# A change to a kernel

A Trainium2 kernel in raw Bass. Each change is traced through the code before it is run; then its result is given, and at the end why.

## The inputs

From the reference program:

~~~python
kernel_name = 'mk_gnn_resnorm_d1_gnn_r32_35d9a3'
~~~

The reference program's inputs, by name, type and shape:

~~~text
x: float32 [3125, 128]
src: int32 [53125]
dst: int32 [53125]
edge_attr_64: float32 [53125, 64]
L0_gnn_W1: float32 [320, 128]
L0_gnn_b1: float32 [128]
L0_gnn_W2: float32 [128, 128]
L0_gnn_b2: float32 [128]
L0_gnn_Wg: float32 [256, 128]
L0_gnn_bg: float32 [128]
L0_gnn_Wt: float32 [256, 128]
L0_gnn_bt: float32 [128]
L0_gnn_gamma: float32 [128]
L0_gnn_beta: float32 [128]
~~~

## The kernel

This version passes the check below. Parts that the changes do not touch are left out, as marked.

~~~python
from contextlib import ExitStack
import numpy as np
import concourse.bass as bass
from concourse import mybir
ALU = mybir.AluOpType
ACT = mybir.ActivationFunctionType
AX = mybir.AxisListType
F32 = mybir.dt.float32
I32 = mybir.dt.int32
F32R = mybir.dt.float32r
BF16 = mybir.dt.bfloat16
F16 = mybir.dt.float16
U16 = mybir.dt.uint16
P = 128
D = 128
# ... lines 16 to 22 left out
CLOSE = 3
# ... lines 24 to 42 left out
def gnn_kernel(nc, x, xT, src_pt, dst_pt, dst_flat, base_tab, open_tab, efT,
# ... lines 44 to 46 left out
    NB, NT, ITERS = shapes(N, dst_pt.shape[1] * P)
    FINAL = ITERS - 1
# ... lines 49 to 52 left out
    LAST = NB - 1
    LAST_S = 1
    NS = 2
# ... lines 56 to 59 left out
    with ExitStack() as ctx:
        def sb(name, shape, dt=F32):
            return ctx.enter_context(nc.sbuf_tensor(name, shape, dt))
        def ps(name, shape):
            return ctx.enter_context(nc.psum_tensor(name, shape, F32))
        def sem(name):
            return ctx.enter_context(nc.semaphore(name))
# ... lines 67 to 70 left out
        x_all = sb("x_all", [P, NB, D])
# ... lines 72 to 84 left out
        beta_bc = sb("beta_bc", [P, D])
# ... lines 86 to 137 left out
        xb = [sb(f"xb{s}", [P, D]) for s in range(NS)]
# ... lines 139 to 141 left out
        mvs = sb("mvs", [P, 2, 2])
# ... lines 143 to 146 left out
        rstd = sb("rstd", [P, 2])
        mv_one = sb("mv_one", [P, 2])
# ... lines 149 to 152 left out
        mv_out = sb("mv_out", [P, 2])
        rstd_out = sb("rstd_out", [P, 1])
        rstd_pair = sb("rstd_pair", [P, 2])
        mv_end = sb("mv_end", [P, 2])
        rstd_end = sb("rstd_end", [P, 1])
# ... lines 158 to 163 left out
        sgath = sb("sgath", [P, 2, D])
        sh = sb("sh", [P, D])
        shift = sb("shift", [P, 1])
        soh = sb("soh", [P, P])
        pre = [ps(f"pre{j}", [P, GT * D]) for j in range(NG)]
        pagg = [ps(f"pagg{r}", [P, 512]) for r in range(SUMS)]
        pnx = ps("pnx", [P, 512])
        pna = ps("pna", [P, 512])
        pflag = pagg[1]
        pfold = pnx
        pxw = pagg[1]
        psrcb = pna[:, KEPT:KEPT + NQ * P // 2]
        px = [pnx, pre[0]]
        pa = [pna, pre[1]]
        turned = [pnx, pna]
        banks = pre + pagg[0:1]
        XCH = 4
        NCH = -(-NB // XCH)
        STORES = ((0, 3), (3, 5), (5, NCH))
        w1s_in = sem("w1s_in")
        w1d_in = sem("w1d_in")
        xT_in = [sem(f"xT_in{c}") for c in range(NCH)]
        tab_in = sem("tab_in")
        wgt_in = sem("wgt_in")
        b1_in = sem("b1_in")
        bc_in = sem("bc_in")
        src_in = sem("src_in")
        win_in = sem("win_in")
        ones_ready = sem("ones_ready")
        iota_ready = sem("iota_ready")
        tab_mm = sem("tab_mm")
        psrc_sb = sem("psrc_sb")
        pdst_sb = sem("pdst_sb")
        psrc_out = sem("psrc_out")
        pdst_out = sem("pdst_out")
        prep = sem("prep")
        PREP = 21
        BASE_COL = 7
        NODE_P = 4
        ids_ready = sem("ids_ready")
# ... lines 204 to 209 stand in the diff
        bad_mm = sem("bad_mm")
        flag_ready = sem("flag_ready")
        vec_zero = sem("vec_zero")
        half = sem("half")
        fold_mm = sem("fold_mm")
        fold_ready = sem("fold_ready")
        edges_in = [sem(f"edges_in{j}") for j in range(NG)]
        window_in = [sem(f"window_in{j}") for j in range(NG)]
        gath_in = [sem(f"gath_in{j}") for j in range(NG)]
        idx_ready = sem("idx_ready")
        srcf_ready = sem("srcf_ready")
        src16_ready = sem("src16_ready")
        src16_out = sem("src16_out")
        srcb_in = sem("srcb_in")
        srcb_kept = sem("srcb_kept")
        part_ready = [sem(f"part_ready{k}") for k in range(PIECES)]
        rest_ready = sem("rest_ready")
        pick_ready = [sem(f"pick_ready{q}") for q in range(NQ)]
        turn_done = sem("turn_done")
        rowsT_ready = sem("rowsT_ready")
        away_ready = sem("away_ready")
        ohT_ready = sem("ohT_ready")
        cnt_kept = sem("cnt_kept")
        vec_split = sem("vec_split")
        bias_in = sem("bias_in")
        cnt_ready = sem("cnt_ready")
        oh_ready = sem("oh_ready")
        pre_done = [sem(f"pre_done{j}") for j in range(NG)]
        sum_done = sem("sum_done")
        h_ready = sem("h_ready")
        zero_ready = sem("zero_ready")
        agg_done = sem("agg_done")
        sums_kept = sem("sums_kept")
        pair_ready = sem("pair_ready")
        shift_done = sem("shift_done")
        added = sem("added")
        root_ready = sem("root_ready")
        power_ready = sem("power_ready")
        passed = sem("passed")
        blk_in = [sem(f"blk_in{s}") for s in range(NS)]
# ... lines 250 to 256 left out
        chain = [sem(f"chain{s}") for s in range(NS)]
# ... lines 258 to 273 left out
        def first(b):
            return isinstance(b, int) and b == 0
        def in_turn(b):
            return (b, 0, b)
        ENDING = (LAST, LAST_S, 0)
        NEWTON = 3
        AT_MOM1 = 4
        AT_RSTD = AT_MOM1 + 2
        AT_APPLY = AT_RSTD + 2 + 3 * NEWTON
        AT_MOM2 = AT_APPLY + 2
        CHAIN = AT_MOM2 + 2
        CHAIN_ONE = CHAIN + 2 + 2 * NEWTON
        ROOT = 1 + 3 * NEWTON
        CLOSING_2 = (LAST - 2) * CHAIN
        CLOSING_1 = CLOSING_2 + CHAIN - ROOT
        def take_waits(eng):
            eng.sem_inc(passed, 1)
        def near(i, j, d):
            up, jj = divmod(j + d, NG)
            ii = i + up if up else i
            if isinstance(ii, int) and not 0 <= ii < ITERS:
                return None
            return ii, jj
        def out_buffer(b):
            return oblk_end[b - (LAST + 1 - OWN)] if isinstance(b, int) and b > LAST - OWN else oblk
        def closed(i, back=0):
            b = i - (LAG + back)
            return None if isinstance(b, int) and b < 0 else b
        def run_iterations(eng, body, between={}):
# ... lines 303 to 306 left out
            with eng.Fori(LAG + 3, FINAL - 1) as i:
                body(i)
            body(FINAL - 1)
            body(FINAL)
        def is_picked(i, j):
            return j in PICKED and (not isinstance(i, int) or OPENING <= i < FINAL)
        def gathers(i, j):
            return PC if is_picked(i, j) else GT
        def gathered(i, j):
            if j not in PICKED:
                return i * (16 * GT) + 16 * GT
            if isinstance(i, int):
# ... lines 319 to 322 left out
        def load_edges(eng, i, j):
            e0 = (i * TILES + j * GT) * P
            eng.dma_start(dstb[DE:P, j, :],
                          dst_flat[0:1, bass.ds(e0, GT * P)].to_broadcast([WIN, GT * P])).then_inc(edges_in[j], 16)
            eng.dma_start(edge_rows(i)[0:DE, j, :], efT[:, bass.ds(e0, GT * P)]).then_inc(edges_in[j], 16)
        def load_base(eng, i, j):
            return eng.value_load(base_i[0:1, bass.ds(i * NG + j, 1)], min_val=0, max_val=N)
        def out_store(eng, b):
            eng.wait_ge(out_ready, b + 1)
            if isinstance(b, int) and b == LAST:
                eng.dma_start(out[b * P:N, :], out_buffer(b)[0:ROWS_LAST, :]).then_inc(out_done, 16)
            else:
                eng.dma_start(out[bass.ds(b * P, P), :], out_buffer(b)[:, :]).then_inc(out_done, 16)
# ... lines 336 to 341 left out
        def _(sp):
# ... lines 343 to 349 left out
            for j in range(NG):
                base = load_base(sp, 0, j)
                sp.dma_start(xw[:, j, :], xT[:, bass.ds(base, WIN)]).then_inc(xw_in, 16)
# ... lines 353 to 363 left out
            def load_rest():
# ... lines 365 to 367 left out
                sp.dma_start(beta_bc[:, :], beta.to_broadcast([P, D])).then_inc(bc_in, 16)
            def load_sources(i):
                if isinstance(i, int) and i == OPENING:
# ... lines 371 to 374 left out
                sp.dma_start(srcb[:, :], src16_d[bass.ds(i, 1), :].to_broadcast([P, NQ * P])).then_inc(srcb_in, 16)
            def block_load(b, s=0):
# ... lines 377 to 379 left out
                sp.dma_start(xT_blk[s][:, :], xT[:, bass.ds(b * P, P)]).then_inc(sent, 16)
                sp.dma_start(x_all[:, bass.ds(b, 1), :].rearrange("p a f -> p (a f)"),
                             x[bass.ds(b * P, P), :]).then_inc(sent, 16)
            def body(i):
                if first(i):
                    return
                for j in range(NG):
# ... lines 387 to 390 left out
                    if not (isinstance(i, int) and i == 1 and j < AHEAD):
                        load_edges(sp, i, j)
                    if isinstance(i, int) and i == 1 and j == 0:
                        sp.wait_ge(pdst_out, 16 * len(STORES))
                    sp.dma_start(win[DE:P, j, :], pdst_d[bass.ds(base, WIN), :]).then_inc(window_in[j], 16)
                    if j == 1 and closed(i, 1) is not None:
# ... lines 397 to 404 left out
            with sp.If(bad_v == 0):
# ... lines 406 to 409 left out
                block_load(LAST - 1)
                block_load(LAST, LAST_S)
                for b in range(LAST - 3, LAST - 1):
                    out_store(sp, b)
                out_store(sp, LAST - 1)
                out_store(sp, LAST)
            with sp.Else():
                load_rest()
                def load_tile(t):
                    if not isinstance(t, int):
                        sp.wait_ge(g_pre, t)
                    sp.dma_start(sef[:, :], efT[:, bass.ds(t * P, P)]).then_inc(g_ef, 16)
                load_tile(0)
                with sp.Fori(1, NT) as t:
                    load_tile(t)
                loop_blocks(sp, block_load)
            sp.wait_ge(out_done, 16 * NB)
        @block.gpsimd
        def _(pool):
            nc.gpsimd.iota(iota_i[:, :], pattern=[[1, P]], base=0, channel_multiplier=0).then_inc(iota_ready, 1)
            nc.gpsimd.iota(node_i[:, :], pattern=[[0, 1]], base=WIN, channel_multiplier=-1).then_inc(iota_ready, 1)
            pool.wait_ge(src_in, 16)
            for j in range(NG):
                for c in range(GT):
                    nc.gpsimd.indirect_dma_start(
                        out=gath[:, j, c, :], out_offset=None, in_=x,
                        in_offset=bass.IndirectOffsetOnAxis(ap=src_i[:, j * GT + c:j * GT + c + 1], axis=0)
                    ).then_inc(gath_in[j], 16)
            pool.wait_ge(flag_ready, 1)
            bad_v = pool.value_load(flag[0:1, 0:1], min_val=0, max_val=3 * P)
            def body(i):
                if first(i):
                    return
                for j in range(NG):
                    if isinstance(i, int) and i == 1:
                        pool.wait_ge(idx_ready, 1)
                        pool.wait_ge(turn_done, j + 1)
                    else:
                        pool.wait_ge(idx_ready, i * NG + (j + 2 - 2 * NG))
                        pool.wait_ge(sum_done, i * NG + (j + 1 - 2 * NG))
                        take_waits(pool)
                    for c in range(gathers(i, j)):
                        nc.gpsimd.indirect_dma_start(
                            out=gath[:, j, c, :], out_offset=None, in_=psrc_d,
                            in_offset=bass.IndirectOffsetOnAxis(ap=idx[:, j, c:c + 1], axis=0)).then_inc(gath_in[j], 16)
            pool.wait_ge(psrc_out, 16 * len(STORES))
            def root(k, y):
                n = 2 if k < 2 else 1
                nc.gpsimd.tensor_tensor(y, var_eps[k][:, 0:n], power[:, 0:n], ALU.pow).then_inc(root_ready, 1)
            with pool.If(bad_v == 0):
                run_iterations(pool, body)
# ... lines 461 to 473 stand in the diff
                def gather_tile(t):
                    pool.wait_ge(g_idx, t + 1)
                    if not isinstance(t, int):
                        pool.wait_ge(g_sum, t)
                        take_waits(pool)
                    for c, table in enumerate((psrc_d, pdst_d)):
                        nc.gpsimd.indirect_dma_start(
                            out=sgath[:, c, :], out_offset=None, in_=table,
                            in_offset=bass.IndirectOffsetOnAxis(ap=sidx[:, c:c + 1], axis=0)).then_inc(g_gath, 16)
                gather_tile(0)
                with pool.Fori(1, NT) as t:
                    gather_tile(t)
        @block.scalar
        def _(act):
            act.dma_start(src_i[:, :], src_pt).then_inc(src_in, 16)
            act.dma_start(base_i[:, :], base_tab.to_broadcast([P, NBASE])).then_inc(base_in, 16)
            act.dma_start(dst_i[:, :], dst_pt).then_inc(tab_in, 16)
            act.dma_start(open_i[:, :], open_tab.to_broadcast([P, NBASE])).then_inc(tab_in, 16)
            act.wait_ge(ones_ready, 1)
            nc.scalar.activation(sh[:, 0:1], ones[:, 0:1], ACT.Silu).then_inc(half, 1)
            act.wait_ge(src_in, 16)
            nc.scalar.activation(idx[:, :, :], src_i[:, TILES:2 * TILES].rearrange("p (j c) -> p j c", c=GT),
                                 ACT.Copy).then_inc(idx_ready, 1)
            nc.scalar.activation(aggcnt[:, 0, :].rearrange("p (b f) -> p b f", f=P),
                                 ones[:, :].rearrange("p (a f) -> p a f", a=1).to_broadcast([P, NB, P]),
                                 ACT.Copy, scale=0.0).then_inc(zero_ready, 1)
            act.wait_ge(prep, NODE_P)
            nc.scalar.activation(node_ids[:, :, :], iota_f[:, 0:NB].rearrange("p (b a) -> p b a", a=1)
                                 .to_broadcast([P, NB, P]), ACT.Identity, bias=node_p[:, 0:1],
                                 scale=float(P)).then_inc(ids_ready, 1)
            act.wait_ge(xT_in[EDGES_AT], 16)
            for j in range(NG):
                load_edges(act, 0, j)
            def load_weights():
                for dst_ap, src_ap in ((wx[:, 0:D], Wg[0:D, :]), (wx[:, D:2 * D], Wt[0:D, :]),
                                       (wa[:, 0:D], Wg[D:2 * D, :]), (wa[:, D:2 * D], Wt[D:2 * D, :]),
                                       (vec[0:1, 2 * D:3 * D], bg), (vec[0:1, 3 * D:4 * D], bt)):
                    act.dma_start(dst_ap, src_ap).then_inc(wgt_in, 16)
            def halve():
                act.wait_ge(wgt_in, 16 * 8)
                for w in (wx[:, 0:D], wa[:, 0:D], vec[0:1, 2 * D:3 * D]):
# ... lines 515 to 525 left out
            def stage_copy(b, s, m):
                if not first(m):
                    act.wait_ge(node_mm, b)
                nc.scalar.activation(ablk[s][:, :], aggcnt[:, 0, bass.ds(b * P, P)], ACT.Copy).then_inc(ablk_ready, 1)
# ... lines 530 to 539 left out
            def onehot_T(i, j):
                act.wait_ge(edges_in[j], i * 32 + 32)
                nc.scalar.activation(edge_rows(i)[DE:P, j, :], dstb[DE:P, j, :], ACT.Abs,
                                     bias=base_col[DE:P, bass.ds(i * NG + j, 1)]).then_inc(away_ready, 1)
# ... lines 544 to 546 left out
            def next_idx(i, j):
                act.wait_ge(gath_in[j], gathered(i, j))
                nc.scalar.activation(idx[:, j, :], src_i[:, bass.ds(i * TILES + (TILES + j * GT), GT)],
# ... lines 550 to 555 left out
            def keep_sources(i):
                act.wait_ge(srcb_in, i * 16 - 16 * (OPENING - 1))
                if isinstance(i, int) and i == OPENING:
# ... lines 559 to 585 left out
            def body(i):
                for j in range(NG):
                    if not (isinstance(i, int) and (i in (0, FINAL) or i == 1 and j == 0)):
# ... lines 589 to 591 left out
                    if isinstance(i, int) and i == FINAL and j == CLOSE:
                        act.wait_ge(added, i * NG + CLOSE)
                        stage_copy(*in_turn(closed(i)))
                        stage_xg(*in_turn(closed(i)))
                        silu(i, j)
                        keep_sums(i, j)
                        stage_tanh(*in_turn(LAST - 1))
# ... lines 599 to 607 left out
                    if j == 0 and not (isinstance(i, int) and i == 1):
                        onehot_T(*near(i, j, 3))
                    if j == 1 and closed(i, 1) is not None:
                        stage_tanh(*in_turn(closed(i, 1)))
# ... lines 612 to 614 left out
                    if j == 0 and isinstance(i, int) and i == 1:
                        onehot_T(1, 3)
                    if j == 1 and isinstance(i, int) and i == 1:
                        halve()
                    if j == 0 and closed(i, 1) is not None:
                        stage_xg(*in_turn(closed(i, 1)))
                    if j > 0 and near(i, j, 3):
                        onehot_T(*near(i, j, 3))
                    if j == CLOSE and closed(i) is not None:
                        act.wait_ge(added, i * NG + CLOSE)
                        stage_copy(*in_turn(closed(i)))
                    if j == 1 and closed(i, 3) is not None:
                        out_store(act, closed(i, 3))
                    if isinstance(i, int) and i == 2 and j == 1:
# ... lines 629 to 634 left out
            with act.If(bad_v == 0):
# ... lines 636 to 641 left out
                stage_copy(*ENDING)
                stage_xg(*ENDING)
                stage_tanh(*ENDING)
            with act.Else():
# ... lines 646 to 649 left out
                def idx_tile(t):
                    if not isinstance(t, int):
                        act.wait_ge(g_gath, 32 * t)
                    nc.scalar.activation(sidx[:, 0:1], src_i[:, bass.ds(t, 1)], ACT.Copy).then_inc(g_idx_half, 1)
                    nc.scalar.activation(sidx[:, 1:2], dst_i[:, bass.ds(t, 1)], ACT.Copy).then_inc(g_idx, 1)
                    act.wait_ge(g_sum, t + 1)
                    if not isinstance(t, int):
# ... lines 657 to 662 left out
                def stage(b):
                    stage_copy(*in_turn(b))
                    stage_xg(*in_turn(b))
                    stage_tanh(*in_turn(b))
# ... lines 667 to 669 left out
        def _(pe):
# ... lines 671 to 689 left out
            for w, w_in in ((w1s, w1s_in), (w1d, w1d_in)):
                pe.wait_ge(w_in, 16)
                for c in range(NCH):
                    lo, hi = c * XCH, min((c + 1) * XCH, NB)
                    if w is w1s:
# ... lines 695 to 707 left out
                if w is w1s:
# ... lines 709 to 730 left out
            def node_bias(b, s, m):
                if isinstance(b, int):
# ... lines 733 to 737 left out
            def node_agg(b, s, m):
                if isinstance(b, int):
# ... lines 740 to 755 left out
            def open_picks(i, j):
                if isinstance(i, int) and i == OPENING:
# ... lines 758 to 802 left out
            def body(i):
                for j in range(NG):
                    if near(i, j, -1):
                        agg_products(*near(i, j, -1))
                    if j == 0 and closed(i, 1) is not None:
                        node_x(*in_turn(closed(i, 1)))
                        node_bias(*in_turn(closed(i, 1)))
                    if near(i, j, 2) and not first(near(i, j, 2)[0]):
                        pre_products(*near(i, j, 2))
                    if isinstance(i, int) and i == FINAL and j == CLOSE:
                        node_x(*in_turn(LAST - 1))
                        node_x(*ENDING)
                    if near(i, j, -1):
                        shift_sums(*near(i, j, -1))
                    if j == 0 and closed(i, 1) is not None:
# ... lines 818 to 820 left out
                        node_agg(*in_turn(closed(i, 1)))
# ... lines 822 to 825 left out
                    if isinstance(i, int) and i == FINAL and j == CLOSE:
                        idle_products(2, 7)
                    if isinstance(i, int) and i == 1 and j == 2:
                        fold()
            with pe.If(bad_v == 0):
# ... lines 831 to 839 left out
                node_agg(*in_turn(LAST - 1))
                node_bias(*in_turn(LAST - 1))
                agg_products(FINAL, NG - 1)
                shift_sums(FINAL, NG - 1)
                node_agg(*ENDING)
                node_bias(*ENDING)
            with pe.Else():
                pe.wait_ge(pdst_sb, NCH)
                fold()
                def sum_tile(t):
                    pe.wait_ge(g_ef, t * 16 + 16)
                    if not isinstance(t, int):
# ... lines 852 to 864 left out
                def stage(b):
                    node_x(*in_turn(b))
                    node_bias(*in_turn(b))
                    node_agg(*in_turn(b))
                loop_blocks(pe, stage)
        @block.vector
        def _(dve):
# ... lines 872 to 874 left out
            nc.vector.memset(mvs[:, :, :], 1.0).then_inc(prep, 1)
# ... lines 876 to 881 left out
            nc.vector.tensor_scalar(node_p[:, :], node_f[:, :], -1.0, float(WIN + AWAY), ALU.mult, ALU.add).then_inc(prep, 1)
            nc.vector.tensor_scalar(ident[:, :], iota_f[:, :], node_f[:, 0:1], float(WIN), ALU.add,
# ... lines 884 to 891 left out
            nc.vector.tensor_scalar(base_col[:, :], base_f[:, :], -1.0, node_f[:, 0:1], ALU.mult,
                                    ALU.add).then_inc(prep, 1)
            def keep_chunk(n):
# ... lines 895 to 899 left out
                else:
                    b1v = b1_bc[:, :].rearrange("p (a f) -> p a f", a=1).to_broadcast([P, hi - lo, D])
                    nc.vector.tensor_tensor(pst[:, 1, lo:hi, :], bk, b1v, ALU.add).then_inc(pdst_sb, 1)
# ... lines 903 to 924 left out
            nc.vector.tensor_reduce(bad[:, 3:4], bad[:, 0:3], AX.X, ALU.add).then_inc(bad_ready, 1)
# ... lines 926 to 929 left out
            nc.vector.tensor_scalar(src16[:, :], pflag[0:ITERS, P:(1 + NQ) * P], float(AWAY), None,
                                    ALU.add).then_inc(src16_ready, 1)
# ... lines 932 to 937 left out
            nc.vector.tensor_tensor(win[DE:P, :, :], pxw[DE:P, 0:NG * D].rearrange("p (j f) -> p j f", f=D),
                                    b1_bc[DE:P, :].rearrange("p (a f) -> p a f", a=1).to_broadcast([WIN, NG, D]),
                                    ALU.add).then_inc(xw_ready, 1)
            done(5)
            nc.vector.tensor_copy(ident16[:, :], ident[:, :]).then_inc(prep, 1)
            nc.vector.tensor_tensor(pair[:, :], ident[:, 0:WIN], ident[:, WIN:P], ALU.add).then_inc(pair_ready, 1)
            nc.vector.memset(biasw[:, :], 0.0).then_inc(prep, 1)
            for s in range(NS):
                nc.vector.memset(cblk[s][:, :], 0.0).then_inc(prep, 1)
            done(19)
            for row in (HI, LO):
                nc.vector.memset(biasw[row:row + 1, 2 * D:2 * D + 1], 1.0).then_inc(vec_zero, 1)
            for s in range(NS):
                nc.vector.memset(cblk[s][EACH:EACH + PIECES, :], 1.0).then_inc(prep, 1)
            dve.wait_ge(flag_ready, 1)
            bad_v = dve.value_load(flag[0:1, 0:1], min_val=0, max_val=3 * P)
            MAGIC = float(0x5F3759DF - 0x40400000)
            def after(s, m, n, per):
                dve.wait_ge(chain[s], m * per + n)
            def count_rows(b, s, m):
                if not first(m):
                    dve.wait_ge(node_x_mm, b)
                blk = bass.ds(b * P, P)
                nc.vector.tensor_scalar(cblk[s][HI:LO + 1, :], aggcnt[HI:LO + 1, 1, blk], 1.0, None,
                                        ALU.max).then_inc(cnt_ready, 1)
                nc.vector.tensor_scalar(cblk[s][SOME:SOME + PIECES, :], aggcnt[SOME:SOME + PIECES, 1, blk], 0.0, None,
                                        ALU.is_gt).then_inc(cnt_ready, 1)
                dve.wait_ge(cnt_ready, b * 2 + 2)
                nc.vector.scalar_tensor_tensor(out=cblk[s][LO:LO + 1, :], in0=aggcnt[LO:LO + 1, 1, blk], scalar=1.0,
                                               in1=cblk[s][LO:LO + 1, :], op0=ALU.max,
                                               op1=ALU.subtract).then_inc(cblk_ready, 1)
            def split_bias():
                dve.wait_ge(fold_ready, 2)
                nc.vector.tensor_copy(vec_parts[:, 0, :], vec[:, :]).then_inc(vec_split, 1)
                dve.wait_ge(vec_split, 1)
                nc.vector.tensor_tensor(vec_rest[:, :], vec[:, :], vec_parts[:, 0, :],
                                        ALU.subtract).then_inc(vec_split, 1)
                dve.wait_ge(vec_split, 2)
                nc.vector.tensor_copy(vec_parts[:, 1, :], vec_rest[:, :]).then_inc(vec_split, 1)
                dve.wait_ge(vec_split, 3)
                nc.vector.tensor_tensor(vec_parts[:, 2, :], vec_rest[:, :], vec_parts[:, 1, :],
                                        ALU.subtract).then_inc(vec_split, 1)
            def gate_sum(b, s, m, per=CHAIN, less=0):
                dve.wait_ge(xg_ready, b + 1)
                nc.vector.reciprocal(rcp[s][:, :], px[s][:, 2 * D:2 * D + 1]).then_inc(chain[s], 1)
                after(s, m, 1 - less, per)
                dve.wait_ge(node_mm, b + 1)
                if not first(m):
# ... lines 986 to 997 stand in the diff
                xv = x_all[:, bass.ds(b, 1), :].rearrange("p a f -> p (a f)")
                nc.vector.tensor_tensor(diff[s][:, :], xv, th[s][:, D:2 * D], ALU.subtract).then_inc(chain[s], 1)
                if shift:
                    shift_x(b, s, m)
                after(s, m, (2 if shift else 3) - less, per)
                nc.vector.scalar_tensor_tensor(out=mix[s][:, :], in0=th[s][:, 0:D], scalar=1.0, in1=diff[s][:, :],
                                               op0=ALU.add, op1=ALU.mult).then_inc(chain[s], 1)
                after(s, m, AT_MOM1 - less, per)
                nc.vector.scalar_tensor_tensor(out=upd[s][:, :], in0=mix[s][:, :], scalar=0.5,
                                               in1=th[s][:, D:2 * D], op0=ALU.mult, op1=ALU.add).then_inc(upd_ready, 1)
                dve.wait_ge(upd_ready, b + 1)
                nc.vector.bn_stats(stats[s][:, :], upd[s][:, :]).then_inc(chain[s], 1)
                after(s, m, AT_MOM1 + 1 - less, per)
                if not isinstance(b, int):
                    take_waits(dve)
                nc.vector.bn_aggr(mv, stats[s][:, :]).then_inc(chain[s], 1)
            def rsqrt_pair(s, m, per=CHAIN):
                after(s, m, AT_RSTD, per)
                nc.vector.tensor_scalar(nhv[:, :], mvs[:, :, 1], EPS, -0.5, ALU.add, ALU.mult).then_inc(chain[s], 1)
                after(s, m, AT_RSTD + 1, per)
                nc.vector.tensor_scalar(yi[:, :], nhv[:, :].bitcast(I32), -0.5, MAGIC,
                                        ALU.mult, ALU.add).then_inc(chain[s], 1)
                for step in range(NEWTON):
                    y = rstd[:, :] if step else yi[:, :].bitcast(F32)
                    after(s, m, AT_RSTD + 2 + 3 * step, per)
                    nc.vector.tensor_tensor(ysq[:, :], y, y, ALU.mult).then_inc(chain[s], 1)
                    after(s, m, AT_RSTD + 3 + 3 * step, per)
                    nc.vector.tensor_tensor(yst[:, :], ysq[:, :], nhv[:, :], ALU.mult).then_inc(chain[s], 1)
                    after(s, m, AT_RSTD + 4 + 3 * step, per)
                    nc.vector.scalar_tensor_tensor(out=rstd[:, :], in0=yst[:, :], scalar=1.5, in1=y,
                                                   op0=ALU.add, op1=ALU.mult).then_inc(chain[s], 1)
            def add_eps(k, var, s, n):
                after(s, 0, n, CHAIN)
                nc.vector.tensor_scalar(var_eps[k][:, 0:(2 if k < 2 else 1)], var, EPS, None, ALU.add).then_inc(chain[s], 1)
            def scale_in(b, s, m, per=CHAIN, less=0, mean=mvs[:, 0, 0:1]):
# ... lines 1033 to 1042 stand in the diff
                after(s, m, AT_MOM2 + 1 - less, per)
                if not isinstance(b, int):
                    take_waits(dve)
                nc.vector.bn_aggr(mv, stats[s][:, :]).then_inc(chain[s], 1)
            def norm_out(b, s, mv, y):
                if out_buffer(b) is oblk and not first(b):
                    dve.wait_ge(out_done, b * 16)
                nc.vector.tensor_scalar(out_buffer(b)[:, :], ysum[s][:, :], mv, y, ALU.subtract,
                                        ALU.mult).then_inc(out_ready, 1)
            def norm_one(b, s, m, per):
                after(s, m, CHAIN, per)
                nc.vector.tensor_scalar(nhv_one[:, :], mv_one[:, 1:2], EPS, -0.5, ALU.add, ALU.mult).then_inc(chain[s], 1)
                after(s, m, CHAIN + 1, per)
                nc.vector.tensor_scalar(yi_one[:, :], nhv_one[:, :].bitcast(I32), -0.5, MAGIC,
                                        ALU.mult, ALU.add).then_inc(chain[s], 1)
                for step in range(NEWTON):
                    y = rstd_one[:, :] if step else yi_one[:, :].bitcast(F32)
                    after(s, m, CHAIN + 2 + 2 * step, per)
                    nc.vector.scalar_tensor_tensor(out=yst_one[:, :], in0=y, scalar=y, in1=nhv_one[:, :],
                                                   op0=ALU.mult, op1=ALU.mult).then_inc(chain[s], 1)
                    after(s, m, CHAIN + 3 + 2 * step, per)
                    nc.vector.scalar_tensor_tensor(out=rstd_one[:, :], in0=yst_one[:, :], scalar=1.5, in1=y,
                                                   op0=ALU.add, op1=ALU.mult).then_inc(chain[s], 1)
                after(s, m, CHAIN_ONE, per)
                norm_out(b, s, mv_one[:, 0:1], rstd_one[:, :])
            def prepare(i, j):
                if not first(i):
                    dve.wait_ge(agg_done, i * NG + (j + 1 - NG))
                i0 = iota_f[:, 0:WIN].rearrange("p (a w) -> p a w", a=1).to_broadcast([P, GT, WIN])
                r0 = (rel[:, bass.ds(i * TILES + j * GT, GT)].rearrange("p (k a) -> p k a", a=1)
                      .to_broadcast([P, GT, WIN]))
                nc.vector.tensor_tensor(onehot[:, j, :, :], i0, r0, ALU.is_equal).then_inc(oh_ready, 1)
            def add_rows(i, j):
                dve.wait_ge(pre_done[j], i + 1)
                dve.wait_ge(gath_in[j], gathered(i, j))
                z = pre[j][:, 0:gathers(i, j) * D].rearrange("p (c f) -> p c f", f=D)
                nc.vector.tensor_tensor(z, z, gath[:, j, 0:gathers(i, j), :], ALU.add).then_inc(sum_done, 1)
            def pick_sources(i, j, lo, hi):
                q = PICKED.index(j)
                dve.wait_ge(srcb_kept, i - (OPENING - 1))
                row = psrcb[:, q * P // 2:(q + 1) * P // 2].bitcast(U16)
                for b0 in range(lo, hi, SPAN):
                    pk = nc.vector.tensor_tensor(pick[q][:, b0:b0 + SPAN, :],
                                                 row.rearrange("p (a e) -> p a e", a=1)
                                                 .to_broadcast([P, SPAN, P]), node_ids[:, b0:b0 + SPAN, :],
                                                 ALU.is_equal)
                if hi == NB:
                    pk.then_inc(pick_ready[q], 1)
            def add_window(i, j, base):
                dve.wait_ge(shift_done, i * NG + (j + 1))
                if not (first(i) and j == 0):
                    dve.wait_ge(added, i * NG + j)
                w = aggcnt[:, :, bass.ds(base, WIN)]
                nc.vector.tensor_tensor(w, w, pagg[j % SUMS][:, D:D + 2 * WIN]
                                        .rearrange("p (a w) -> p a w", w=WIN), ALU.add).then_inc(added, 1)
            def norm_pair(b):
                rsqrt_pair(0, b)
                if not first(b):
                    after(0, b, AT_APPLY, CHAIN)
                    norm_out(b - 1, 0, mvs[:, 1, 0:1], rstd[:, 1:2])
                scale_in(b, 0, b)
                norm_in(b, 0, b)
            def body(i):
# ... lines 1106 to 1111 stand in the diff
                    if back:
                        base = load_base(dve, *back)
                    if near(i, j, 1) and j < CLOSE and not first(i):
                        prepare(*near(i, j, 1))
                    if isinstance(i, int) and i == 1 and j == 1:
                        third_piece(1).then_inc(part_ready[2], 1)
                    if j == 2 and closed(i, 1) is not None and not (isinstance(i, int) and i == FINAL):
                        norm_pair(closed(i, 1))
                    picks = near(i, j, NG) and is_picked(*near(i, j, NG))
                    if picks:
                        pick_sources(*near(i, j, NG), 0, 2 * SPAN)
                    if back:
                        add_window(*back, base)
                    if j == 0 and closed(i, 1) is not None:
                        gate_sum(*in_turn(closed(i, 1)))
                    if j == CLOSE and closed(i) is not None:
                        dve.wait_ge(added, i * NG + CLOSE)
                        count_rows(*in_turn(closed(i)))
                    if picks:
                        pick_sources(*near(i, j, NG), 2 * SPAN, NB)
                    if near(i, j, 1) and j == CLOSE:
                        prepare(*near(i, j, 1))
                    if j == 3 and closed(i, 1) is not None:
                        moments_out(*in_turn(closed(i, 1)), mvs[:, 1, :])
                    if j == 1 and closed(i, 1) is not None and not (isinstance(i, int) and i == FINAL):
                        mix_in(*in_turn(closed(i, 1)))
            def third_piece(k):
                dve.wait_ge(part_ready[1], k + 1)
                end = NB if k else NB // 2
                for b0 in range(k * (NB // 2), end, FEW):
                    few = slice(b0, min(b0 + FEW, end))
                    last = nc.vector.tensor_tensor(parts[:, 2, few, :], rest[:, few, :], parts[:, 1, few, :],
                                                   ALU.subtract)
# ... lines 1145 to 1160 stand in the diff
                gate_sum(*one, less=ROOT)
# ... lines 1162 to 1185 stand in the diff
                norm_out(LAST, LAST_S, mv_one[:, 0:1], rstd_one[:, :])
            with dve.If(bad_v == 0):
                def take_rest(lo, hi):
                    for b0 in range(lo, hi, FEW):
                        few = slice(b0, min(b0 + FEW, hi))
                        last = nc.vector.tensor_tensor(rest[:, few, :], pst[:, 0, few, :], parts[:, 0, few, :],
                                                       ALU.subtract)
                    last.then_inc(rest_ready, 1)
                rows_back(1)
                for j in range(NG):
                    prepare(0, j)
                rows_back(2)
                dve.wait_ge(part_ready[0], 1)
                dve.wait_ge(tab_mm, 2 * NCH)
                take_rest(0, NB // 2)
                rows_back(3)
                take_rest(NB // 2, NB)
                third_piece(0)
                dve.wait_ge(ids_ready, 1)
                dve.wait_ge(zero_ready, 2)
                run_iterations(dve, body, {2: split_bias})
                close_last()
            with dve.Else():
                def sum_tile(t):
                    dve.wait_ge(g_pre, t + 1)
                    dve.wait_ge(g_gath, t * 32 + 32)
                    if not isinstance(t, int):
                        dve.wait_ge(g_h, t)
                    nc.vector.tensor_tensor(pre[1][:, 0:D], pre[0][:, 0:D], sgath[:, 0, :], ALU.add).then_inc(g_sum0, 1)
                    dve.wait_ge(g_sum0, t + 1)
                    nc.vector.tensor_tensor(pre[1][:, 0:D], pre[1][:, 0:D], sgath[:, 1, :], ALU.add).then_inc(g_sum, 1)
                    if not isinstance(t, int):
                        dve.wait_ge(g_oh, t * NB)
                    nc.vector.tensor_copy(shift[:, :], dst_f[:, bass.ds(t, 1)]).then_inc(g_shift, 1)
                    with dve.Fori(0, NB) as b:
                        dve.wait_ge(g_shift, t * (NB + 1) + b + 1)
                        nc.vector.tensor_scalar(soh[:, :], iota_f[:, :], shift[:, 0:1], None,
                                                ALU.is_equal).then_inc(g_oh, 1)
                        dve.wait_ge(g_oh, t * NB + b + 1)
                        nc.vector.tensor_scalar(shift[:, :], shift[:, :], float(P), None,
                                                ALU.subtract).then_inc(g_shift, 1)
                        dve.wait_ge(g_mm, t * NB + b + 1)
                        w = aggcnt[:, 0:2, bass.ds(b * P, P)]
                        nc.vector.tensor_tensor(w, w, pagg[0][:, 0:2 * P].rearrange("p (a w) -> p a w", a=2),
                                                ALU.add).then_inc(g_added, 1)
# ... lines 1231 to 1236 left out
                def stage(b):
                    count_rows(*in_turn(b))
                    gate_sum(*in_turn(b), CHAIN_ONE)
                    mix_in(*in_turn(b), CHAIN_ONE)
                    rsqrt_pair(0, b, CHAIN_ONE)
                    scale_in(*in_turn(b), CHAIN_ONE)
                    norm_in(*in_turn(b), CHAIN_ONE)
                    moments_out(*in_turn(b), mv_one[:, :], CHAIN_ONE)
                    norm_one(*in_turn(b), CHAIN_ONE)
                loop_blocks(dve, stage)
def kernel(x, src, dst, edge_attr_64, L0_gnn_W1, L0_gnn_b1, L0_gnn_W2, L0_gnn_b2, L0_gnn_Wg, L0_gnn_bg,
# ... lines 1248 to 1257 left out
    opened = np.array([[P * max(i - LAG + (j >= CLOSE), 0) for j in range(NG)] for i in range(iters)], np.int32)
# ... lines 1259 to 1274 left out
~~~

## The check

Each version is built for the chip and then run in the instruction-level simulator with its race detector on. The run must end, and the outputs must be finite and agree with the reference within bounds. A version can fail by a data race, a semaphore race, a deadlock, NaN or inf, wrong values, a read of memory that it has not written, or a refusal by the build. The simulator fills memory that was never written with NaN and refuses most reads of bytes that still belong to an earlier tile. The race detector takes semaphore waits and drains, with what follows from them, as order. Queue order serves between TensorE's matmuls and transposes, except in the row-tile case below; on another engine it does not order a compute instruction's write after an earlier compute instruction's read, whatever the distance. It also counts as data races, when nothing orders them, two engines on one PSUM bank and 32-partition quadrant, reads included; two matmuls from different row tiles of one tiling mode into one bank and quadrant; and two Pool instructions in which different Q7 cores both read or both write the same 16 partitions, the cores being counted from each operand's start partition. A wait on an engine's compute instruction covers its earlier compute instructions. Most reads of SBUF or PSUM bytes last written under another tensor's name are refused, padding included.

## Change 1, to the kernel above

~~~diff
--- before.py
+++ after.py
@@ -204,6 +204,8 @@
         PREP_IDENT = 5
         base_in = sem("base_in")
         xw_in = sem("xw_in")
+        xb_early = sem("xb_early")
+        xb_last = [sb(f"xb_last{r}", [P, D]) for r in range(2)]
         xw_mm = sem("xw_mm")
         xw_ready = sem("xw_ready")
         bad_ready = sem("bad_ready")
@@ -461,13 +463,13 @@
                 pool.wait_ge(power_ready, 1)
                 pool.wait_ge(chain[0], CLOSING_2 + AT_RSTD + 1)
                 root(0, rstd[:, :])
-                pool.wait_ge(chain[0], CLOSING_1 + AT_RSTD + 1)
+                pool.wait_ge(chain[0], CLOSING_1 + AT_RSTD)
                 root(1, rstd_pair[:, :])
-                pool.wait_ge(chain[1], AT_RSTD + 1)
+                pool.wait_ge(chain[1], AT_RSTD)
                 root(3, rstd_end[:, :])
-                pool.wait_ge(chain[0], CLOSING_1 + CHAIN - ROOT + 1)
+                pool.wait_ge(chain[0], CLOSING_1 + CHAIN - ROOT)
                 root(2, rstd_out[:, :])
-                pool.wait_ge(chain[1], CHAIN - ROOT + 1)
+                pool.wait_ge(chain[1], CHAIN - ROOT)
                 root(4, rstd_one[:, :])
             with pool.Else():
                 pool.wait_ge(pdst_out, 16 * len(STORES))
@@ -986,12 +988,17 @@
                     dve.wait_ge(th_ready, b)
                 nc.vector.scalar_tensor_tensor(out=gt[s][:, :], in0=pa[s][:, 0:2 * D], scalar=rcp[s][:, :],
                                                in1=xg[s][:, :], op0=ALU.mult, op1=ALU.add).then_inc(gt_ready, 1)
-            def shift_x(b, s, m):
+            def shift_x(b, s, m, to=None):
                 dve.wait_ge(blk_in[s], m * 32 + 32)
                 if isinstance(b, int):
                     dve.wait_ge(bc_in, 32)
-                nc.vector.tensor_tensor(xb[s][:, :], x_all[:, bass.ds(b, 1), :].rearrange("p a f -> p (a f)"),
-                                        beta_bc[:, :], ALU.add).then_inc(chain[s], 1)
+                shifted = nc.vector.tensor_tensor(xb[s][:, :] if to is None else to[:, :],
+                                                  x_all[:, bass.ds(b, 1), :].rearrange("p a f -> p (a f)"),
+                                                  beta_bc[:, :], ALU.add)
+                if to is None:
+                    shifted.then_inc(chain[s], 1)
+                else:
+                    shifted.then_inc(xb_early, 1)
             def mix_in(b, s, m, per=CHAIN, shift=True, less=0, mv=mvs[:, 0, :]):
                 dve.wait_ge(th_ready, b + 1)
                 dve.wait_ge(blk_in[s], m * 32 + 32)
@@ -1033,10 +1040,13 @@
                 after(s, m, AT_APPLY - less, per)
                 nc.vector.scalar_tensor_tensor(out=scaled[s][:, :], in0=upd[s][:, :], scalar=mean,
                                                in1=gamma_bc[:, :], op0=ALU.subtract, op1=ALU.mult).then_inc(chain[s], 1)
-            def norm_in(b, s, m, per=CHAIN, less=0, y=rstd[:, 0:1]):
+            def norm_in(b, s, m, per=CHAIN, less=0, y=rstd[:, 0:1], xb_from=None):
                 after(s, m, AT_APPLY + 1 - less, per)
+                if xb_from is not None:
+                    dve.wait_ge(xb_early, 2)
                 nc.vector.scalar_tensor_tensor(out=ysum[s][:, :], in0=scaled[s][:, :], scalar=y,
-                                               in1=xb[s][:, :], op0=ALU.mult, op1=ALU.add).then_inc(chain[s], 1)
+                                               in1=(xb[s] if xb_from is None else xb_from)[:, :], op0=ALU.mult,
+                                               op1=ALU.add).then_inc(chain[s], 1)
             def moments_out(b, s, m, mv, per=CHAIN, less=0):
                 after(s, m, AT_MOM2 - less, per)
                 nc.vector.bn_stats(stats[s][:, :], ysum[s][:, :]).then_inc(chain[s], 1)
@@ -1106,6 +1116,9 @@
                 for j in range(NG):
                     if isinstance(i, int) and i == FINAL and j == CLOSE:
                         return
+                    if isinstance(i, int) and i == FINAL and j == CLOSE - 1:
+                        mix_in(*in_turn(LAST - 2))
+                        add_eps(0, mvs[:, :, 1], 0, CLOSING_2 + AT_RSTD)
                     if not first(i):
                         add_rows(i, j)
                     back = near(i, j, -1)
@@ -1145,16 +1158,16 @@
                 return last
             def close_last():
                 two, one = in_turn(LAST - 2), in_turn(LAST - 1)
-                mix_in(*two)
-                add_eps(0, mvs[:, :, 1], 0, CLOSING_2 + AT_RSTD)
+                scale_in(*two, less=ROOT)
+                shift_x(*one, to=xb_last[0])
+                shift_x(*ENDING, to=xb_last[1])
                 add_window(FINAL, CLOSE - 1, load_base(dve, FINAL, CLOSE - 1))
                 base = load_base(dve, FINAL, NG - 1)
+                dve.wait_ge(root_ready, 1)
+                norm_out(LAST - 3, 0, mvs[:, 1, 0:1], rstd[:, 1:2])
                 dve.wait_ge(added, FINAL * NG + CLOSE)
                 count_rows(*one)
-                scale_in(*two, less=ROOT)
                 add_rows(FINAL, NG - 1)
-                dve.wait_ge(root_ready, 1)
-                norm_out(LAST - 3, 0, mvs[:, 1, 0:1], rstd[:, 1:2])
                 dve.wait_ge(out_ready, LAST - 2)
                 norm_in(*two, less=ROOT)
                 moments_out(*two, mvs[:, 1, :], less=ROOT)
@@ -1162,24 +1175,23 @@
                 add_window(FINAL, NG - 1, base)
                 dve.wait_ge(added, ITERS * NG)
                 count_rows(*ENDING)
-                mix_in(*one, less=ROOT)
-                add_eps(1, mvs[:, :, 1], 0, CLOSING_1 + AT_RSTD)
-                scale_in(*one, less=2 * ROOT)
+                mix_in(*one, less=ROOT + 1, shift=False)
+                add_eps(1, mvs[:, :, 1], 0, CLOSING_1 + AT_RSTD - 1)
+                scale_in(*one, less=2 * ROOT + 1)
                 gate_sum(*ENDING)
-                shift_x(*ENDING)
                 dve.wait_ge(root_ready, 2)
                 norm_out(LAST - 2, 0, mvs[:, 1, 0:1], rstd_pair[:, 1:2])
                 dve.wait_ge(out_ready, LAST - 1)
-                norm_in(*one, less=2 * ROOT, y=rstd_pair[:, 0:1])
-                mix_in(*ENDING, shift=False, mv=mv_end[:, :])
-                add_eps(3, mv_end[:, 1:2], LAST_S, AT_RSTD)
-                scale_in(*ENDING, less=ROOT, mean=mv_end[:, 0:1])
-                moments_out(*one, mv_out[:, :], less=2 * ROOT)
-                add_eps(2, mv_out[:, 1:2], 0, CLOSING_1 + CHAIN - ROOT)
+                norm_in(*one, less=2 * ROOT + 1, y=rstd_pair[:, 0:1], xb_from=xb_last[0])
+                mix_in(*ENDING, shift=False, mv=mv_end[:, :], less=1)
+                add_eps(3, mv_end[:, 1:2], LAST_S, AT_RSTD - 1)
+                scale_in(*ENDING, less=ROOT + 1, mean=mv_end[:, 0:1])
+                moments_out(*one, mv_out[:, :], less=2 * ROOT + 1)
+                add_eps(2, mv_out[:, 1:2], 0, CLOSING_1 + CHAIN - ROOT - 1)
                 dve.wait_ge(root_ready, 3)
-                norm_in(*ENDING, less=ROOT, y=rstd_end[:, :])
-                moments_out(*ENDING, mv_one[:, :], less=ROOT)
-                add_eps(4, mv_one[:, 1:2], LAST_S, CHAIN - ROOT)
+                norm_in(*ENDING, less=ROOT + 1, y=rstd_end[:, :], xb_from=xb_last[1])
+                moments_out(*ENDING, mv_one[:, :], less=ROOT + 1)
+                add_eps(4, mv_one[:, 1:2], LAST_S, CHAIN - ROOT - 1)
                 dve.wait_ge(root_ready, 4)
                 norm_out(LAST - 1, 0, mv_out[:, 0:1], rstd_out[:, :])
                 dve.wait_ge(root_ready, 5)
~~~

### Trace

1. The diff, hunk by hunk.
 - Declarations: adds semaphore `xb_early` and SBUF tensors `xb_last0`, `xb_last1`, each [128,128] fp32.
 - Pool: the waits before `root(1)`, `root(3)`, `root(2)` and `root(4)` drop by one.
 - `shift_x` gains `to`, with a different destination and semaphore.
 - `norm_in` gains `xb_from` and a wait `xb_early >= 2`.
 - Vector `body`: at FINAL, j = 2, it runs `mix_in(LAST-2)` and `add_eps(0, ...)`.
 - `close_last`, first half: `scale_in(*two)`, the two early shifts and `norm_out(LAST-3)` move forward.
 - `close_last`, second half: `less` grows by one for `one` and `ENDING`, and `shift_x(*ENDING)` goes.

2. Constants. NEWTON = 3, so AT_MOM1 = 4, AT_RSTD = 6, AT_APPLY = 6+2+9 = 17, AT_MOM2 = 19, CHAIN = 21, ROOT = 10. Let C2 = CLOSING_2 = (LAST-2)*21 and C1 = CLOSING_1 = C2+11. A wait for block LAST-1 at n-less is then C2+21+n-less = C1+10+n-less.

3. Block LAST-2, now partly in `body`. `close_last` is preceded by `gate_sum(*in_turn(closed(i, 1)))` at FINAL, j = 0. The act engine treats `closed(FINAL)` as LAST-1, so `closed(FINAL,1)` is LAST-2. The reciprocal gives C2+1. In `mix_in`: diff C2+2, shift C2+3, wait C2+2, mix C2+4, wait C2+4, upd on `upd_ready`, bn_stats C2+5, wait C2+5, bn_aggr C2+6. `add_eps(0)` waits C2+6 and gives C2+7, which is what Pool awaits for `root(0)`. The numbers agree. The body's ordinary `mix_in` excludes FINAL, so it does not run twice.

4. Can the early `mix_in` deadlock? It needs `th_ready >= LAST-1`. Scalar runs `stage_tanh(*in_turn(closed(i, 1)))` at j = 1 with no exclusion of FINAL. For earlier i, `mix_in` sits at the end of Vector's j = 1; the new place is the start of j = 2, so no Vector instruction lies between the two positions. `prepare(FINAL,2)`, `add_rows(FINAL,1)` and `add_window(FINAL,0)` are already issued. The block's load precedes `block_load(LAST - 1)` on SP, although its exact line is left out. Scalar's silu lines are also left out; no printed line makes stage_tanh at j = 1 depend on `add_rows(FINAL,2)`.

5. Old readers under the early `mix_in`. It overwrites `xb[0]`, `mvs[:,0,:]`, `stats[0]` and `upd[0]`. Their readers are steps of LAST-3, up to chain C2 (`moments_out` at FINAL-1, j = 3). Gate_sum's wait for C2+1 covers all of them, since a wait on a Vector instruction covers earlier ones. `add_eps(0)` reads both halves of `mvs[:,:,1]`, finished at C2 and C2+6.

6. `scale_in(*two, less=ROOT)`: wait C2+7, increment C2+8. It writes `scaled[0]`, last read by `norm_in(LAST-3)`, which is below C2. Mean `mvs[:,0,0:1]` is complete.

7. The early shifts. `shift_x(*one, to=xb_last[0])` waits `blk_in[0] >= (LAST-1)*32+32`, which is every load so far on that semaphore; `ENDING` waits `blk_in[1] >= 32`. `beta_bc` waits `bc_in >= 32`. Could these loads depend on a later Vector step? SP issues `block_load(LAST - 1)` and `block_load(LAST, LAST_S)` before any closing out_store. PE runs `node_x(*ENDING)` ahead of `shift_sums(FINAL,2)`, which `add_window(FINAL, CLOSE-1)` needs. So the loads already had to be issued before that add_window could finish. Their own waits are left out, but they cannot rest on anything after it. No cycle arises.

8. Why separate buffers? `norm_in(*two)` still reads `xb[0]`, whose value for LAST-2 came at C2+3. The early shift for LAST-1 goes to `xb_last[0]`, so nothing is overwritten. Both operands of the add are SBUF fp32 at partition 0, as is the output. Each early shift increments `xb_early` once, on Vector, and the only wait is for 2. The sole writers of `xb_last` precede its readers, under its own name.

9. Moved `norm_out(LAST-3)`. `root_ready >= 1` needs `power_ready` and C2+7. Pool's earlier loop waits only for sums about two groups back, so it is not held by `add_rows(FINAL,3)`, which now comes later. Pool's write of `rstd` follows C2+7 and hence all old reads. If the output is `oblk`, the wait is `out_done >= (LAST-3)*16`; act stores `closed(FINAL,3)` = LAST-4 at j = 1, so it is met. `norm_in(*two)` overwrites `ysum[0]` after `out_ready >= LAST-2`, which this norm_out supplies.

10. Finish of `two`: norm_in waits C2+8, gives C2+9; moments_out gives C2+10 and C2+11 = C1. Its write of `mvs[:,1,:]` follows the read by norm_out through `out_ready` and the read by add_eps through C2+7.

11. Block `one`. Reciprocal gives C1+1, wait C1+10+1-10 = C1+1. `mix_in(less=11, shift=False)`: diff gives C1+2; the wait is 3-11+10 = C1+2. Is the 3 in this branch one too many? `less` was enlarged exactly for that. mix C1+3, wait 4-11+10 = 3; bn_stats C1+4, wait 4; aggr C1+5. `add_eps(1, ..., C1+5)` gives C1+6, Pool waits `CLOSING_1 + AT_RSTD` = C1+6. scale_in(less=21): wait 17-21+10 = 6, gives 7. norm_in: wait 18-21+10 = 7, gives 8. moments_out: waits 8, 9; gives 9, 10. `add_eps(2, C1+10)` gives C1+11; Pool waits C1+21-10 = C1+11.

12. Block `ENDING`, chain[1], m = 0. Reciprocal 1. diff 2, wait 3-1 = 2; mix 3, wait 3; bn_stats 4, wait 4; aggr 5. add_eps(3) waits 5, gives 6; Pool waits 6. scale_in: 17-11 = 6, gives 7. norm_in: 18-11 = 7, gives 8. moments_out: 8 and 9, gives 9 and 10. add_eps(4) waits 21-10-1 = 10, gives 11; Pool waits 11.

13. Pool roots run 0, 1, 3, 2, 4. `root_ready` 3 is thus `rstd_end`, 4 is `rstd_out`, 5 is `rstd_one`, matching Vector's waits. Removing `shift_x(*ENDING)` removes waits on `blk_in[1]` and `bc_in`; `mix_in(*ENDING)` waits for `blk_in[1]` itself, and the early shift took `bc_in`.

14. Other chain users. The Else path calls shift_x with `to` unset and norm_in with `xb_from` unset, so counts stay 21-based. SBUF grows by 1 KiB per partition; the total cannot be formed from printed lines. PSUM use does not change place: add_rows(FINAL,3) still precedes gate_sum(one).

15. Weighing. All shifted counts meet their producers exactly, and no cycle or unordered overwrite was found. The riskiest new access is the early write for LAST-1 while block LAST-2 still needs its shifted rows; `to=xb_last[0]` with `dve.wait_ge(xb_early, 2)` closes it. Remaining doubt lies in left-out waits and space. The forecast is a pass.

Verdict before the run: it passes the check (chance of passing: 90 in 100).

### Result

The version passed the check. It also gave the right result on a Trainium2 chip.

## Why change 1 passed

A near version deadlocked:

~~~text
DeadlockException: Deadlock detected!
simulate(): machine quiescent with 9 timeline(s) still parked — deadlock:
  Core 0: DVE waits for PL, PL waits for DVE.
  The program has branches, so an instruction said to be still to come may never run.
  Core 0: DVE is stuck at I-5192 (TensorScalarPtr, kernel.py:1060): root_ready (Sem181) is 3 and must be >= 4. PL I-1263 (TensorTensor, kernel.py:460) would add 1, but PL is stuck at it; 1 more instruction would add to it.
[cut]
~~~

From that version to this one:

~~~diff
--- before.py
+++ after.py
@@ -464,11 +464,11 @@
                 pool.wait_ge(chain[0], CLOSING_2 + AT_RSTD + 1)
                 root(0, rstd[:, :])
-                pool.wait_ge(chain[0], CLOSING_1 + AT_RSTD + 1)
+                pool.wait_ge(chain[0], CLOSING_1 + AT_RSTD)
                 root(1, rstd_pair[:, :])
-                pool.wait_ge(chain[1], AT_RSTD + 1)
+                pool.wait_ge(chain[1], AT_RSTD)
                 root(3, rstd_end[:, :])
-                pool.wait_ge(chain[0], CLOSING_1 + CHAIN - ROOT + 1)
+                pool.wait_ge(chain[0], CLOSING_1 + CHAIN - ROOT)
                 root(2, rstd_out[:, :])
-                pool.wait_ge(chain[1], CHAIN - ROOT + 1)
+                pool.wait_ge(chain[1], CHAIN - ROOT)
                 root(4, rstd_one[:, :])
             with pool.Else():
~~~

The easiest break is the pairing of Pool's root waits with Vector's `chain` totals. Sending the early shift to `xb_early` removes one increment from `chain[0]` after CLOSING_1 and one from `chain[1]`.

With C1 = CLOSING_1, block LAST-1 now ends with `add_eps(2, ...)` raising `chain[0]` to C1+11. Pool's `pool.wait_ge(chain[0], CLOSING_1 + CHAIN - ROOT)` asks for C1+21-10 = C1+11, so it is met.

The near version kept `+ 1`. Its wait for `root(1)`, C1+7, was still met, one instruction late, by `scale_in(*one)`. Its wait for `root(3)`, 7, was met by `scale_in(*ENDING)`. Its wait for `root(2)`, C1+12, exceeded the last value anything produces. The message fits: `root_ready` is 3 and must reach 4, Vector is stuck in `norm_out` before block LAST-1's output, and Pool's stuck TensorTensor is `root(2)`, the fourth root in the order 0, 1, 3, 2, 4. `root(4)` is the one more instruction that would add; its old wait, 12, was also above the final 11 (not run separately).

The deciding rule comes from the code and the message: a wait must not exceed the total its increments can reach. This version also gave the right result on the chip.

The trace in hindsight. Steps 11 to 13 decided it: they recount both chains and match every Pool wait that the change lowers, and the root order 0, 1, 3, 2, 4. Recounted, their numbers hold.

Step 9 is false where it says Pool's loop waits "only for sums about two groups back". `sum_done` is counted from iteration 1, so `i * NG + (j + 1 - 2 * NG)` names the sum of group j in iteration i-1, which is NG groups back. Its conclusion stands, since that never reaches `add_rows(FINAL, NG - 1)`.

Steps 4 and 7 rested partly on left-out silu, `node_x` and block-load waits; the pass settles that no cycle arose there. Step 14 is false where it says that the Else path's counts stay 21-based: that path passes `CHAIN_ONE`, which is 21 + 2 + 6 = 29 per block. Its point stands, since with `to` and `xb_from` unset those counts do not change. Step 14 also left the space total open; the build accepted it.

To carry over. When a change moves one instruction's increment off a counted semaphore, recount every absolute wait on it from other engines: a wait one too high may be met late by a following step, but the wait after the last increment never is.
